# A change to a kernel

A Trainium2 kernel in Tile. Each change is traced through the code before it is run; then its result is given, and at the end why.

## The inputs

From the reference program:

~~~python
kernel_name = 'mk_conv_preact_d4_conv_nchw1024_54e504'
~~~

The reference program's inputs, by name, type and shape:

~~~text
x: float32 [1, 1024, 64, 64]
L0_conv_log_A: float32 [64]
L0_conv_dt_w: float32 [1, 64]
L0_conv_dt_b: float32 [1]
L0_conv_ln_w: float32 [64, 64]
L0_conv_ln_b: float32 [64, 64]
L1_conv_weight: float32 [1024, 1024]
L1_conv_bias: float32 [1024, 1]
L2_conv_in_proj_w: float32 [3072, 1024]
L2_conv_in_proj_b: float32 [3072]
L2_conv_dw_w: float32 [1024, 1, 3]
L2_conv_dw_b: float32 [1024]
L2_conv_dbc_w: float32 [34, 1024]
L2_conv_dbc_b: float32 [34]
L2_conv_A_log: float32 [2, 8]
L2_conv_Dparam: float32 [2]
L2_conv_mobius: float32 [2, 4]
L2_conv_out_proj_w: float32 [1024, 1024]
L2_conv_out_proj_b: float32 [1024]
L3_conv_weight: float32 [1024, 1024]
L3_conv_bias: float32 [1024, 1]
~~~

## The kernel

This version passes the check below. Parts that the changes do not touch are left out, as marked.

~~~python
from contextlib import ExitStack
import numpy as np
import concourse.bass as bass
import concourse.tile as tile
from concourse import mybir
from concourse._compat import with_exitstack
F32 = mybir.dt.float32
BF16 = mybir.dt.bfloat16
I32 = mybir.dt.int32
AF = mybir.ActivationFunctionType
ALU = mybir.AluOpType
AX = mybir.AxisListType
PSUM = bass.MemoryType.PSUM
DRAM = bass.MemoryType.DRAM
P = 128
C = 1024
HW = 64
N = HW * HW
CT = C // P
NB = 8
FB = N // NB
TPB = FB // P
NT = N // P
R = FB // HW
# ... lines 25 to 29 left out
LT = LC - S
NK = -(-N // LT)
# ... lines 32 to 36 left out
W1, WX, WR, WG, WO, W3 = range(6)
NW = 3
KH = CT // 2
OG = 2
NG = KH // OG
NP = NB // 2
QB = FB // 2
# ... lines 44 to 48 left out
HN = N // 2
T0 = HN // P
TR = HW // 2
TW = HW // T0
CH = 2
NPIECE = T0 // 4
_PAR = [("b1", CT), ("bin", OI), ("dww", 3 * CT), ("dwb", CT), ("bout", CT), ("b3", CT),
        ("logA", 2), ("lnw", NT), ("lnb", NT), ("dtw", T0), ("dtb", 1),
        ("Alog", S), ("D", 1), ("mob", 4 * HEADS), ("dbcb", HEADS * NF)]
_CST = [("ident", P), ("fold", LC), ("same", P), ("upto", LC), ("far", LC), ("eye", LC), ("eye8", S),
        ("spec", NF2), ("from", 1), ("to", NK), ("group", P), ("row", P),
        ("gx", NT), ("gy", NT), ("flip", 7)]
def _columns(spec):
    at, out = 0, {}
# ... lines 63 to 69 left out
def tile_net(ctx: ExitStack, tc: tile.TileContext, x, par_d, cst_d, w_d, w2_d, dbcw_d, out):
    nc = tc.nc
    const = ctx.enter_context(tc.tile_pool(name="const", bufs=1))
    psum = ctx.enter_context(tc.tile_pool(name="psum", bufs=2, space=PSUM))
    gemm = [None]
    def ps_tp(name):
        return psum.tile([P, FB], F32, tag="tp", name=name)
    dram = ctx.enter_context(tc.tile_pool(name="dram", bufs=1, space=DRAM))
    def ps_tile(tag, bufs, name):
        pool = psum if tag == "tp" else phase[0]
        return pool.tile([P, FB], F32, tag=tag, bufs=bufs, name=name)
    x0_d, x1_d, x2_d = (dram.tile([C, N], F32, name=f"x{i}_d") for i in range(3))
    s_d = [[[dram.tile([P, KH * OG * P], F32, name=f"s{m}_{g}_{i}_d") for i in range(4)]
            for g in range(NG)] for m in range(NW)]
    s2_d = {m: dram.tile([7, 7, P, 2 * QO], F32, name=f"s2_{m}_d") for m in (WG, WO, W3)}
    res_d = dram.tile([C, N], F32, name="res_d")
    tok_d = dram.tile([HEADS * N + NSPEC, DH + NF2], F32, name="tok_d")
    y_d = dram.tile([HEADS * N + P * NK, DH], F32, name="y_d")
# ... lines 88 to 93 left out
    def pcol(name, i, rows=P):
        at = PAR[name].start + i
        return par[:rows, at : at + 1]
    X = [None] * NB
    places = [2, 3, 0, 1]
    def load(nb, d):
        at = places.pop(0)
        places.append(at)
        X[nb] = image[:, :, at * FB : (at + 1) * FB]
        nc.sync.dma_start(X[nb], d[:, nb * FB : (nb + 1) * FB].rearrange("(ct p) n -> p ct n", p=P))
    def save(nb, d):
        nc.scalar.dma_start(d[:, nb * FB : (nb + 1) * FB].rearrange("(ct p) n -> p ct n", p=P), X[nb])
    small = ctx.enter_context(tc.tile_pool(name="small", bufs=2))
    images = ExitStack()
    xpool = images.enter_context(tc.tile_pool(name="xres", bufs=1))
    image = xpool.tile([P, CT, HN], F32, name="image")
    E_ = mybir.EngineType
    stats = const.tile([P, CT, NB, 6], F32, name="stats")
# ... lines 112 to 116 left out
    def finish_of(steps):
        while True:
            try:
                next(steps)
            except StopIteration as stop:
                return stop.value
    def rsqrt(v, n, name, rows=P):
        r = small.tile([P, CT], F32, tag="rs_r", name=f"{name}_r")[:rows, :n]
        t = small.tile([P, CT], F32, tag="rs_t", name=f"{name}_t")[:rows, :n]
# ... lines 126 to 132 left out
    def moments(name, ct0=0, n=CT):
        mv = small.tile([P, 2, CT], F32, tag="gn_mv", name=f"{name}_mv")
# ... lines 135 to 139 left out
    def norm_steps(name, mean, var, n=CT, layernorm=False):
        def tile_(what):
            return small.tile([P, CT], F32, tag=f"gn_{what}", name=f"{name}_{what}")[:, :n]
# ... lines 143 to 152 left out
        v, bias = tile_("v"), tile_("bias")
# ... lines 154 to 161 left out
        nc.vector.scalar_tensor_tensor(bias, centre, -1.0, scale, ALU.mult, ALU.mult)
        return scale, bias
    src = const.tile([P, NK], I32, name="src")
    dst_ = const.tile([P, NK], I32, name="dst")
    nc.vector.tensor_copy(src, cst[:, CST["from"]].to_broadcast([P, NK]))
    nc.vector.tensor_copy(dst_, cst[:, CST["to"]])
    diag = const.tile([P, LC], F32, name="diag")
    nc.vector.tensor_scalar(diag, cst[:, CST["eye"]], pcol("D", 0), None, ALU.mult)
    with tc.tile_pool(name="spec", bufs=1) as sp:
# ... lines 171 to 227 left out
    def sort_work():
        eng, bits = nc.vector, 7
        flip = cst[: HEADS * NT, CST["flip"]]
        def compare(t, new, bit):
# ... lines 232 to 234 left out
            rows, _, w = t.shape
# ... lines 236 to 256 left out
        def turn_over(t, new):
            rows, _, w = t.shape
# ... lines 259 to 263 left out
            nc.scalar.copy(new.rearrange("p c w -> p (c w)"), pt[:w, : 2 * rows])
# ... lines 265 to 294 left out
        for h in range(HEADS):
            r0, full = h * LC + S, (NK - 1) * LT
            perm = perm_d[h * N : (h + 1) * N]
            for idx in (src, dst_):
                nc.gpsimd.dma_start(idx[r0 : r0 + LT, : NK - 1],
                                  perm[:full].rearrange("(k r) o -> r (k o)", r=LT))
                nc.gpsimd.dma_start(idx[r0 : r0 + N - full, NK - 1 :], perm[full:])
    coming = [None]
    def sort_on(quiet, n=2):
        for _ in range(n):
            was = coming[0]
            if was is None or (was == "compare" and not quiet):
                return
            coming[0] = next(order, None)
            if "turn" in (was, coming[0]):
                return
    def pause(n, first=None):
        yield first
        for _ in range(n - 1):
            yield
    def sum_weights(m, pool, dma, parts=2, lag=(0, 0)):
        half = KH * OG * P // parts
        for g, at in ((g, slice(i * half, (i + 1) * half)) for g in range(NG) for i in range(parts)):
            def t(name, src=None):
                w = pool.tile([P, half], F32, tag=f"s_{name}", name=f"s{m}_{g}_{name}_{at.start}", bufs=1)
                if src is not None:
# ... lines 321 to 333 left out
    def sum_weights2(m, pool, dma, width=P, lag=(0, 0)):
# ... lines 335 to 337 left out
        for c in range(2 * QO // width):
            at = slice(c * width, (c + 1) * width)
            w = pool.tile([P, 7, 4, width], F32, tag="s2", name=f"s2_{m}_{c}", bufs=1)
# ... lines 341 to 359 left out
    mean0 = const.tile([P, CT], F32, name="mean0")
    sum0 = const.tile([P, CT, 2 * NPIECE], F32, name="sum0")
    sq0 = const.tile([P, CT, 2 * NPIECE], F32, name="sq0")
    with tc.issue_after(exp_ln.ins), tc.tile_pool(name="l0x", bufs=2) as lx, \
            tc.tile_pool(name="l0x2", bufs=1) as lx2, \
            tc.tile_pool(name="wsum0", bufs=1, side="right") as wsum0, \
            tc.tile_pool(name="l0", bufs=2) as l0, tc.tile_pool(name="ps0", bufs=2, space=PSUM) as ps0, \
            tc.manual_schedule(engines={E_.DVE, E_.Activation, E_.Pool, E_.PE, E_.SP}):
        NU, NI = CT // CH * 2, CT // CH * 2 * NPIECE
# ... lines 369 to 390 left out
        for t in range(T0):
            nc.gpsimd.tensor_scalar(dtm[:, t, :], cst[:, CST["row"]], pcol("dtw", t), None, ALU.mult)
# ... lines 393 to 395 left out
        nmean0 = l0.tile([P, CT], F32, name="nmean0", bufs=1)
        make_scores()
        def unit_stats(u, some):
            c, h = divmod(u, 2)
            for j in some:
                k, i = divmod(j, 4)
                nc.vector.bn_stats(stats[:, c * CH + k, 4 * h + i, :], half(u)[:, k, i * FB : (i + 1) * FB])
# ... lines 403 to 410 left out
        def normalize(n):
            u, j = divmod(n, 4)
            q, k = divmod(j, CH)
            scale, bias = norms[u // 2]
            xn[n] = l0.tile([P, 2, TR, HW // 4], F32, tag=f"xn{k}", name=f"xn{n}")
            part = half(u)[:, k, :].rearrange("p (r a g w) -> p a g r w", r=TR, a=2, g=2)[:, q]
            nc.scalar.activation(xn[n], part, AF.Identity, bias=bias[:, k : k + 1], scale=scale[:, k : k + 1])
# ... lines 418 to 420 left out
        def turn_in(i, share):
            u, g = divmod(i, NPIECE)
            XT[i] = l0.tile([P, 4, CH * P], F32, tag="xt", name=f"xt{i}", bufs=10)
            for b in range(2):
                pt = ps_tp(f"xpt{i}_{b}")
# ... lines 426 to 430 left out
                for j in range(2):
                    at = (u % 2) * T0 + 4 * g + 2 * b + j
                    to, ps = XT[i][:, 2 * b + j, :], pt[:, j * CH * P : (j + 1) * CH * P]
                    if 2 * b + j in share:
                        nc.vector.tensor_scalar(to, ps, pcol("lnw", at), pcol("lnb", at), ALU.mult, ALU.add)
                    else:
                        nc.scalar.activation(to, ps, AF.Identity, bias=pcol("lnb", at), scale=pcol("lnw", at))
        def row_dt(i):
            u, g = divmod(i, NPIECE)
            if g == 0:
                PD[u] = ps0.tile([P, FB], F32, tag="pd", name=f"pd{u}")
# ... lines 442 to 444 left out
        def decay(u, step):
            if step == 0:
# ... lines 447 to 450 left out
                nc.scalar.activation(e, v, AF.Abs, bias=pcol("dtb", 0))
                nc.scalar.activation(e, e, AF.Exp, scale=-1.0)
                nc.scalar.activation(m, v, AF.Relu, bias=pcol("dtb", 0))
                nc.scalar.activation(e, e, AF.Ln, bias=1.0)
# ... lines 455 to 457 left out
            else:
                A[u] = ps0.tile([P, FB], F32, tag="a", name=f"a{u}")
# ... lines 460 to 473 left out
        def turn_back(i):
            PB[i] = []
            for k in range(CH):
                pb = ps0.tile([P, 4, P], F32, tag="pb", name=f"pb{i}_{k}")
                for j in range(4):
                    nc.tensor.transpose(pb[:, j, :], XT[i][:, j, k * P : (k + 1) * P], ident)
                PB[i].append(pb)
        def add_up(i):
            u, g = divmod(i, NPIECE)
            c, h = divmod(u, 2)
            for k in range(CH):
                part = half(u)[:, k, :].rearrange("p (r g q j) -> p g r q j", r=TR, g=4, q=4)[:, g]
                at = h * NPIECE + g
                ps = PB[i][k].rearrange("p j (r q) -> p r q j", r=TR)
                nc.vector.scalar_tensor_tensor(part, ps, 1.0, part, ALU.mult, ALU.add,
                                               accum_out=sum0[:, c * CH + k, at : at + 1])
        def squares(u, j, g=None):
# ... lines 491 to 493 left out
            junk = l0.tile([P, HN // 2], BF16, tag="junk", name=f"junk{u}_{j}_{g}", bufs=1)
            if g is None:
                part, at = half(u)[:, k, q * HN // 2 : (q + 1) * HN // 2], h * NPIECE + q
            else:
                part = half(u)[:, k, :].rearrange("p (r w) -> p r w", r=TR)[:, :, 16 * g : 16 * g + 16]
                at = h * NPIECE + g
                junk = junk[:, :FB].rearrange("p (r w) -> p r w", r=TR)
            nc.scalar.activation(junk, part, AF.Square, bias=nmean0[:, ct : ct + 1], accum_out=sq0[:, ct, at : at + 1])
        sums = (None for m in (W1, WX) for _ in sum_weights(m, wsum0, nc.gpsimd, lag=(1, 0)))
# ... lines 503 to 534 left out
        chain = iter(())
        for i in range(NI):
# ... lines 537 to 566 left out
            next(chain, None)
# ... lines 568 to 576 left out
            next(sums, None)
        for _ in sums:
# ... lines 579 to 582 left out
        mean1 = const.tile([P, CT], F32, name="mean1")
        var1 = const.tile([P, CT], F32, name="var1")
        off = l0.tile([P, CT], F32, name="off", bufs=1)
# ... lines 586 to 591 left out
    for nb in range(NB // 2, NB):
        X[nb] = image[:, :, (nb - NB // 2) * FB : (nb - NB // 2 + 1) * FB]
    one_step = ExitStack()
    wpool = one_step.enter_context(tc.tile_pool(name="wts", bufs=5, reuse_waits="tile"))
    gemm.append(one_step.enter_context(tc.tile_pool(name="gemm", bufs=2, space=PSUM)))
    bpool = one_step.enter_context(tc.tile_pool(name="bsets", bufs=KH, reuse_waits="tile"))
    turn_ = [0]
    def b_tile(name, k, pair):
        return bpool.tile([P, FB], F32, tag=name, name=f"{name}_{pair}_{k}")
    def b_sets(B, make, first=False, eng=None):
        def plain(name, row, col):
            B[name] = []
            for k in range(KH):
                t = b_tile(name, k, B["name"])
                make(t, row * KH + k, col)
                B[name].append(t)
        def comb(name, one, two, ks, eng):
            if name not in B:
                B[name] = [b_tile(name, k, B["name"]) for k in range(KH)]
            for k in ks:
                eng.tensor_tensor(B[name][k], B[one][k], B[two][k], ALU.subtract)
        slow = nc.vector if first else eng or nc.gpsimd
        plain("b21", 1, 0)
        yield
        plain("b11", 0, 0)
        yield
        plain("b22", 1, 1)
        yield
        plain("t1", 0, 1)
        comb("t1", "t1", "b11", range(KH), nc.vector)
        yield
        comb("t2", "b22", "t1", range(KH), slow)
        yield
        for name, one, two in (("t3", "t2", "b11"), ("t4", "b21", "t2")):
            for ks in ((0, 1), (2, 3)):
                comb(name, one, two, ks, eng or nc.gpsimd)
                yield
    def weights(m, g, i):
        w = wpool.tile([P, KH, OG * P], F32, tag="w", name=f"w{m}_{g}_{i}")
        d = w_d[m, g, (0, 1, 3)[i]] if i < 3 else s_d[m][g][i - 3]
        with tc.issue_after(last_keep.ins):
            nc.sync.dma_start(w, d.rearrange("p (k o) -> p k o", k=KH))
        return w
    def multiply(m, B, put, add, fine=False):
        for g in range(NG):
            one, two = ("A", "B") if turn_[0] == 0 else ("B", "A")
            turn_[0] ^= 1
            def banks(tag, what):
                return [gemm[-1].tile([P, FB], F32, tag=tag, name=f"mm{what}_{m}_{B['name']}_{g}_{i}")
                        for i in range(OG)]
            def product(to, i, name, fresh):
                w = weights(m, g, i)
                for o in range(OG):
                    for k in range(KH):
                        nc.tensor.matmul(to[o], w[:, k, o * P : (o + 1) * P], B[name][k],
                                         start=(fresh and k == 0), stop=(k == KH - 1),
                                         skip_group_check=True)
                    if fine and o == 0:
                        yield True
            def out(fn, row, col, ps):
                for o in range(OG):
                    fn(row * KH + g * OG + o, col, ps[o])
            b = banks(two, 2)
            yield from product(b, 1, "b21", True)
            out(put, 0, 0, b)
            yield
            a = banks(one, 1)
            yield from product(a, 0, "b11", True)
            out(add, 0, 0, a)
            yield
            b = banks(two, 3)
            yield from product(b, 6, "b22", True)
            out(put, 0, 1, b)
            yield
            yield from product(a, 4, "t2", False)
            out(put, 1, 0, a)
            yield
            b = banks(two, 7)
            yield from product(b, 5, "t3", True)
            out(put, 1, 1, b)
            yield
            yield from product(a, 3, "t1", False)
            out(add, 0, 1, a)
            out(add, 1, 1, a)
            yield
# ... lines 677 to 683 stand in the diff
                if before is not None:
                    before(pairs[i])
# ... lines 686 to 694 stand in the diff
            left = 7 * NG * len(mats)
            for m in mats:
                for half in multiply(m, B, lambda o, c, ps: put(m, o, 2 * pair + c, ps),
                                     lambda o, c, ps: add(m, o, 2 * pair + c, ps), fine):
                    if half:
                        yield True
                        continue
                    if tell:
                        yield False
                    left -= 1
                    next(steps if left < 5 else late, None)
# ... lines 706 to 712 stand in the diff
            sc, bi = scale[:, ct : ct + 1], bias[:, ct : ct + 1]
            nc.scalar.activation(t, X[nb][:, ct, :], AF.Identity, bias=bi, scale=sc)
        return make
    def pointwise(name, m, bias_name, order, src, dst):
        norm = finish_of(norm_steps(f"gn{name}", mean1, var1))
        def before(pair):
            for nb in (2 * pair, 2 * pair + 1):
                if X[nb] is None:
                    load(nb, src)
        def put(m, o, nb, ps):
            part = X[nb][:, o, :]
            nc.vector.scalar_tensor_tensor(part, ps, pcol(bias_name, o), part, ALU.add, ALU.add)
        def add(m, o, nb, ps):
            part = X[nb][:, o, :]
            nc.vector.tensor_tensor(part, ps, part, ALU.add)
            take_stats(nb, o)
        def after(pair):
            for nb in (2 * pair, 2 * pair + 1):
                save(nb, dst)
        yield from run(order, [m], normed(norm), put, add, before, after)
    sum_pool = tc.tile_pool(name="sums", bufs=1, side="right")
    sum1 = sum_pool.__enter__()
    def forget(pairs):
        for pair in pairs:
            X[2 * pair] = X[2 * pair + 1] = None
    EARLY, LATE = [0, 1], [2, 3]
    forget(EARLY)
    order = sort_work()
    coming[0] = next(order)
    sums = (busy for f in (sum_weights(WR, sum1, nc.scalar, lag=(1, 1)),
                               sum_weights2(WG, sum1, nc.scalar, lag=(1, 1))) for busy in f)
    with tc.manual_schedule(engines={E_.DVE, E_.PE, E_.Pool, E_.Activation}):
        for i, _ in enumerate(pointwise("l1", W1, "b1", [3, 2] + EARLY, x0_d, x1_d)):
            busy = next(sums, None) if i % 14 < 13 else None
            sort_on(not busy and 3 < i % 14 < 13)
        for _ in sums:
            pass
    sum_pool.__exit__(None, None, None)
    norm2 = group_norm("gn2")
    def before2(pair):
# ... lines 753 to 758 stand in the diff
        both = pa.tile([P, CT, NV], F32, name="both", bufs=1)
        row = pa2.tile([P, 2 * TPB + 1, HEADS, NF2], F32, name="row", bufs=1)
        carry = pa.tile([P, CT, 2], F32, name="carry", bufs=1)
        end = pa.tile([P, CT], F32, name="end", bufs=1)
        xs, done, accs = {}, {}, {}
        dbcb = par[:, PAR["dbcb"]]
        def tok_rows(t0, q, n, c0, h):
            return tok_d[h * N + t0 : h * N + t0 + q * P, c0 : c0 + n].rearrange("(q p) c -> p q c", p=P)
        def conv(o, nb):
            side = nb % 2
            xo = xs[o]
            n = f"{o}_{nb}"
            cv = psa.tile([P, FB], F32, tag="cv", name=f"cvp{n}", bufs=2)
            if side == 1:
                nc.vector.tensor_copy(carry[:, o, :], xo[:, 2 * FB :])
            at = side * FB
            nc.scalar.activation(cv, xo[:, at : at + FB], AF.Identity, bias=pcol("dwb", o),
                                 scale=pcol("dww", 3 * o))
            for t in (1, 2):
                nc.vector.scalar_tensor_tensor(cv, xo[:, at + t : at + t + FB], pcol("dww", 3 * o + t), cv,
                                               ALU.mult, ALU.add)
            if nb == NB - 1:
                e = end[:, o : o + 1]
                nc.vector.tensor_scalar(e, xo[:, 2 * FB : 2 * FB + 1], pcol("dww", 3 * o), pcol("dwb", o),
                                        ALU.mult, ALU.add)
                nc.vector.scalar_tensor_tensor(e, xo[:, 2 * FB + 1 :], pcol("dww", 3 * o + 1), e,
                                               ALU.mult, ALU.add)
            return o, nb, cv
        def turn(o, nb, cv):
            pair, side = divmod(nb, 2)
            h, c0 = o // KH, (o % KH) * P
            t0 = nb * FB - 1
            n = f"{o}_{nb}"
            xt = pa.tile([P, TPB, NV], F32, tag="xt", name=f"l2xt{n}", bufs=3)
            for q0 in (0, 2):
                pt = ps_tp(f"l2pt{n}_{q0}")[:, : 2 * NV]
                for q in range(2):
                    nc.tensor.matmul(pt[:, q * NV : (q + 1) * NV], cv[:, (q0 + q) * P : (q0 + q + 1) * P],
                                     both[:, o, :], start=True, stop=True)
                nc.scalar.copy(xt[:, q0 : q0 + 2, :].rearrange("p q c -> p (q c)"), pt)
            if pair not in accs:
                accs[pair] = pa.tile([P, 2 * TPB + 1, HEADS * NF], F32, tag="acc", name=f"acc{pair}", bufs=2)
            acc = accs[pair][:, side * TPB : (side + 1) * TPB, :]
            old = acc if nb in done else dbcb.unsqueeze(1).to_broadcast([P, TPB, HEADS * NF])
            done[nb] = True
            nc.gpsimd.tensor_tensor(acc, xt[:, :, P:], old, ALU.add)
            xt = xt[:, :, :P]
            if nb == 0:
                nc.sync.dma_start(tok_d[h * N : h * N + P - 1, c0 : c0 + P], xt[1:, 0, :])
                nc.sync.dma_start(tok_rows(t0 + P, TPB - 1, P, c0, h), xt[:, 1:, :])
            else:
                nc.sync.dma_start(tok_rows(t0, TPB, P, c0, h), xt)
        def put2a(m, o, nb, ps):
            pair, side = divmod(nb, 2)
            if side == 0:
                xs[o] = pa.tile([P, 2 + 2 * FB], F32, tag="xs", name=f"xs{o}_{pair}", bufs=4)
                if pair == 0:
                    nc.vector.memset(xs[o][:, :2], 0.0)
                else:
                    nc.vector.tensor_copy(xs[o][:, :2], carry[:, o, :])
            nc.scalar.copy(xs[o][:, 2 + side * FB : 2 + (side + 1) * FB], ps)
        CONVS = 2
        have, ready, due, due2, due3 = set(), [], [], [], []
        def add2a(m, o, nb, ps):
            pair, side = divmod(nb, 2)
            part = xs[o][:, 2 + side * FB : 2 + (side + 1) * FB]
            nc.vector.tensor_tensor(part, ps, part, ALU.add)
            nc.scalar.activation(part, part, AF.Silu, bias=pcol("bin", o))
            have.add((o, nb))
            if side == 0:
                ready.append((o, nb))
                if (o, nb + 1) in have:
                    ready.append((o, nb + 1))
            elif (o, nb - 1) in have:
                ready.append((o, nb))
        def follow():
# ... lines 835 to 838 left out
            due2[:] = []
            for o, nb, ps in made:
                cv = pa.tile([P, FB], F32, tag="cv", name=f"cv{o}_{nb}", bufs=4)
                nc.scalar.activation(cv, ps, AF.Silu)
                due2.append((o, nb, cv))
            due[:] = ready[:CONVS]
            del ready[:CONVS]
        def finish(pair):
            n = 2 * TPB
            yield
            acc = accs[pair].rearrange("p b (h f) -> p b h f", h=HEADS)
            if pair == NP - 1:
                nc.vector.memset(acc[:, n], 0.0)
                nc.scalar.activation(end, end, AF.Silu)
                pe = ps_tp("end_pt")
                nc.tensor.transpose(pe[:CT, :P], end, ident)
                et = pa.tile([CT, P], F32, name="end_t", bufs=1)
                nc.scalar.copy(et, pe[:CT, :P])
                for h in range(HEADS):
                    nc.sync.dma_start(tok_d[h * N + N - 1 : h * N + N, :DH].rearrange("a (b c) -> (a b) c", c=P),
                                      et[h * KH : (h + 1) * KH, :])
                pz = ps_tp("end_dbc")
                for o in range(CT):
                    nc.tensor.matmul(pz[:1, : HEADS * NF], end[:, o : o + 1], both[:, o, P:], start=(o == 0), stop=(o == CT - 1))
                nc.vector.tensor_tensor(accs[pair][:1, n], pz[:1, : HEADS * NF], dbcb[:1], ALU.add)
                n += 1
            def t(name):
                w = pa.tile([P, 2 * TPB + 1, HEADS], F32, tag=f"sp_{name}", name=f"sp_{name}{pair}", bufs=1)
                return w[:, :n]
            f = acc[:, :n]
            v, m, e, u, d = t("v"), t("m"), t("e"), t("u"), t("d")
            nc.vector.tensor_copy(v, f[:, :, :, 0])
            nc.vector.tensor_scalar(m, v, 0.0, None, ALU.max)
            nc.scalar.activation(e, v, AF.Abs)
            nc.scalar.activation(e, e, AF.Exp, scale=-1.0)
            nc.vector.tensor_scalar(u, e, 1.0, None, ALU.add)
            nc.vector.tensor_scalar(d, u, -1.0, None, ALU.add)
            nc.vector.tensor_tensor(d, e, d, ALU.subtract)
            nc.vector.reciprocal(v, u)
            nc.vector.tensor_tensor(d, d, v, ALU.mult)
            nc.scalar.activation(u, u, AF.Ln)
            nc.vector.tensor_tensor(u, u, d, ALU.add)
            nc.vector.tensor_tensor(u, u, m, ALU.add)
            nc.vector.tensor_copy(row[:, :n, :, HS], u)
            t0 = pair * 2 * FB - 1
            for h in range(HEADS):
                nc.vector.tensor_tensor(row[:, :n, h, h * S : (h + 1) * S], f[:, :, h, 1 : 1 + S],
                                        u[:, :, h].unsqueeze(2).to_broadcast([P, n, S]), ALU.mult)
                c0 = (2 * HEADS + h) * S
                nc.vector.tensor_copy(row[:, :n, h, c0 : c0 + S], f[:, :, h, 1 + S :])
                if pair == 0:
                    nc.sync.dma_start(tok_d[h * N : h * N + P - 1, DH:], row[1:, 0, h, :])
                    nc.sync.dma_start(tok_rows(t0 + P, 2 * TPB - 1, NF2, DH, h), row[:, 1 : 2 * TPB, h, :])
                else:
                    nc.sync.dma_start(tok_rows(t0, 2 * TPB, NF2, DH, h), row[:, : 2 * TPB, h, :])
                if n > 2 * TPB:
                    nc.sync.dma_start(tok_d[h * N + N - 1 : h * N + N, DH:], row[:1, 2 * TPB, h, :])
        forget(LATE)
        with tc.manual_schedule(engines={E_.DVE, E_.PE, E_.Pool, E_.Activation}):
            nc.sync.dma_start(both[:, :, P:], dbcw_d)
            nc.gpsimd.tensor_copy(both[:, :, :P], ident.unsqueeze(1).to_broadcast([P, CT, P]))
            nc.gpsimd.memset(row, 0.0)
            ends, i = iter(()), -1
            for half in run(EARLY + LATE, [WX], normed(norm2), put2a, add2a, before2,
                            last_eng=nc.vector, fine=True, tell=True):
                if half:
                    if due3:
                        turn(*due3.pop(0))
                elif half is False:
                    follow()
                if half is not None:
                    continue
                i += 1
                if i > 14 and i % 14 == 4:
                    ends = finish(i // 14 - 1)
                next(ends, None)
# ... lines 915 to 926 stand in the diff
        for g in (*G2, *B2[0], *B2[1]):
# ... lines 928 to 947 stand in the diff
            nc.gpsimd.indirect_dma_start(
                out=g[:, :], out_offset=None, in_=tok_d[:, :],
                in_offset=bass.IndirectOffsetOnAxis(ap=src[:, k : k + 1], axis=0),
            )
        def step_sums(k):
            steps_[k] = ds = pb.tile([P, LC], F32, tag="ds", name=f"ds{k}")
            nc.scalar.activation(ds, cst[:, CST["upto"]], AF.Identity, scale=rows[k][:, DH + HS : DH + HS + 1])
        def turn_rows(k):
            pr = ps_tp(f"pr{k}")
            R, BC, D = pr[:, :LC], pr[:BW, LC : LC + P + LC], pr[:, 2 * LC + P : 3 * LC + P]
            nc.tensor.matmul(BC, rows[k][:, DH + NF2 - BW :], turn, start=True, stop=True)
            nc.tensor.matmul(R, cst[:, CST["same"]], steps_.pop(k), start=True, stop=True)
            return R, BC, D
        def spread_decay(k, R, BC, D):
            bts, cd = B2[k % 2]
            cts = pb.tile([HS, LC], F32, tag="cts", name=f"cts{k}")
            nc.vector.tensor_copy(cts, BC[64 + 2 * HS : 64 + 3 * HS, P:])
            nc.vector.tensor_copy(bts[:HS], BC[64 : 64 + HS, :P])
            nc.gpsimd.tensor_tensor(cd[:HS], cts.unsqueeze(1).to_broadcast([HS, S, LC]),
                                    eye8.unsqueeze(2).to_broadcast([HS, S, LC]), ALU.mult)
            cj = pb.tile([P, 1], F32, tag="cj", name=f"cj{k}")
            nc.vector.scalar_tensor_tensor(D, R, 1.0, cst[:, CST["eye"]], ALU.mult, ALU.mult,
                                           accum_out=cj)
            nc.vector.scalar_tensor_tensor(D, R, cj, cst[:, CST["far"]], ALU.subtract, ALU.max)
            E = decay_[k] = pb.tile([P, S, LC], F32, tag="E", name=f"E{k}")
            nc.vector.tensor_tensor(E, D.unsqueeze(1).to_broadcast([P, S, LC]),
                                    negA.unsqueeze(2).to_broadcast([P, S, LC]), ALU.mult)
        def cross(k):
            bts, cd = B2[k % 2]
            pg = psb.tile([P, FB], F32, tag="g", name=f"pg{k}")
            nc.tensor.matmul(pg, bts, cd.rearrange("p s t -> p (s t)"), start=True, stop=True)
            return pg
        def weigh(k, pg):
            E = decay_.pop(k)
            Ef = E.rearrange("p s t -> p (s t)")
            nc.vector.tensor_tensor(Ef, Ef, pg, ALU.mult)
            K = pg[:, :LC]
            nc.vector.tensor_reduce(K, E.rearrange("p s t -> p t s"), AX.X, ALU.add)
            for h in range(HEADS):
                at = slice(h * LC, (h + 1) * LC)
                nc.vector.tensor_tensor(G2[k % 2][at, at], K[at], diag[at], ALU.add)
        def apply(k):
            py = psb.tile([P, FB], F32, tag="y", name=f"py{k}")
            nc.tensor.matmul(py, G2[k % 2], rows.pop(k)[:, :DH], start=True, stop=True)
            if k + 1 < NK:
                for h in range(HEADS):
                    nc.scalar.copy(rows[k + 1][h * LC : h * LC + S, :DH], py[h * LC : h * LC + S])
            y = pb.tile([P, DH], F32, tag="y", name=f"y{k}")
            nc.scalar.copy(y, py)
            return y
        def scatter(k, y):
            nc.gpsimd.indirect_dma_start(
# ... lines 1000 to 1018 stand in the diff
            for k in range(-1, NK + 1):
                upto = first + (k + 2) * (total - first) // (NK + 2)
                turned = turn_rows(k + 1) if k + 1 < NK else None
                if k > 0:
                    weigh(k - 1, pgs.pop(k - 1))
                if turned is not None:
                    spread_decay(k + 1, *turned)
                if k + 2 < NK:
                    step_sums(k + 2)
                next_units(upto)
                y = apply(k - 1) if k > 0 else None
                if 0 <= k < NK:
                    pgs[k] = cross(k)
                if k + 1 < NK:
                    nc.scalar.activation(decay_[k + 1], decay_[k + 1], AF.Exp)
                if y is not None:
                    scatter(k - 1, y)
                if 3 < k + 4 < NK:
                    gather(k + 4)
                next_units(upto)
                next(sums, None)
                if len(silus) > 4 or k > NK - 4:
                    activate(4)
            while given < total:
                next_units(total)
            next(units, None)
            while silus:
# ... lines 1046 to 1051 stand in the diff
    xq = ctx.enter_context(tc.tile_pool(name="xq", bufs=4, reuse_waits="tile"))
    bq = ctx.enter_context(tc.tile_pool(name="bq", bufs=13, reuse_waits="tile"))
    tq = ctx.enter_context(tc.tile_pool(name="tq", bufs=2, reuse_waits="tile"))
    yq = ctx.enter_context(tc.tile_pool(name="yq", bufs=2, reuse_waits="tile"))
    pq = ctx.enter_context(tc.tile_pool(name="pq", bufs=2, space=PSUM))
    JOB, HALVES = 49, {"C": (0, 0), "Q": (1, 1), "V": (1, 0)}
    def two_steps(jobs, norm, src_d):
        at = {}
        held = {}
        inner = {}
        bank = {}
        def then(slot, f):
            at.setdefault(slot, []).append(f)
        def tile_of(j, name):
            if (j, name) not in held:
                held[j, name] = bq.tile([P, KH, FB], F32, tag="b", name=f"q{name}_{jobs[j][1]}_{jobs[j][2]}")
            return held[j, name]
        def piece(t, row, col):
            return t[:, 2 * row : 2 * row + 2, col * QB : (col + 1) * QB]
        def rows_of(d, row, nb, k0=0, n=KH):
            r0 = (row * KH + k0) * P
            return d[r0 : r0 + n * P, nb * FB : (nb + 1) * FB].rearrange("(k p) n -> p k n", p=P)
        def fetch(d, pair, row, col, key):
            held[key] = t = xq.tile([P, KH, FB], F32, tag="x", name="x" + "_".join(map(str, key)))
            nc.scalar.dma_start(t, rows_of(d, row, 2 * pair + col))
        def less(eng, to, a, b):
            eng.tensor_tensor(to, a, b, ALU.subtract)
        def fill(j, name, row, col, k):
            ct = row * KH + k
            nc.scalar.activation(tile_of(j, name)[:, k], held[j, "x", name][:, k], AF.Identity,
                                 bias=norm[1][:, ct : ct + 1], scale=norm[0][:, ct : ct + 1])
        def comb(j, to, a, b, k):
            less(nc.vector, tile_of(j, to)[:, k], tile_of(j, a)[:, k], tile_of(j, b)[:, k])
        def inner_sum(j, name, i):
            if i == 0:
                for r in range(2):
                    for c in range(2):
                        inner[j, name, f"b{r + 1}{c + 1}"] = piece(tile_of(j, name), r, c)
            t = f"t{i + 1}"
            inner[j, name, t] = tq.tile([P, 2, QB], F32, tag=t, name=f"{t}_{name}_{jobs[j][1]}_{jobs[j][2]}")
            a, b = (("b12", "b11"), ("b22", "t1"), ("t2", "b11"), ("b21", "t2"))[i]
            less(nc.gpsimd, inner[j, name, t], inner[j, name, a], inner[j, name, b])
        def gate(j, name, row, col, k, step):
            m, pair = jobs[j][1:]
            c = tile_of(j, name)
            if step == 0:
                nc.scalar.activation(c[:, k], c[:, k], AF.Silu, bias=pcol("bin", (m - WX) * CT + row * KH + k))
                nc.scalar.activation(c[:, k], c[:, k], AF.Silu)
            elif step == 1:
                pt = ps_tp(f"ypt{pair}_{name}{k}")
                for q in range(TPB):
                    nc.tensor.transpose(pt[:, q * P : (q + 1) * P],
                                        held[j, "y", name][:, q, k * P : (k + 1) * P], ident)
                nc.vector.tensor_tensor(c[:, k], c[:, k], pt, ALU.mult)
            else:
                nc.gpsimd.dma_start(c[:, k : k + 2], rows_of(res_d, row, 2 * pair + col, k, 2), accum_op=ALU.add)
        def load_y(j, name, row, col):
            held[j, "y", name] = t = yq.tile([P, TPB, DH], F32, tag="y", name=f"yq{jobs[j][2]}_{name}")
            nb = 2 * jobs[j][2] + col
            nc.scalar.dma_start(t, y_d[row * N + nb * FB : row * N + (nb + 1) * FB, :].rearrange(
                "(q p) c -> p q c", p=P))
        def quarter_stats(t, row, nb, k):
            nc.vector.bn_stats(stats[:, row * KH + k, nb, :], t[:, k])
        def plan(j):
            kind, m, pair = jobs[j]
            s0 = j * JOB
            final = j == len(jobs) - 1
            order = ORDER_B if kind == "out" else ORDER_A
            def on(slot, f, *a):
                then(s0 + slot, lambda: f(*a))
            if kind != "out":
                for name, row, col, slot, when in (("b11", 0, 0, -25, -14), ("b12", 0, 1, -14, -3),
                                                   ("b21", 1, 0, -10, -1), ("b22", 1, 1, 1, 8)):
                    on(slot, fetch, src_d, pair, row, col, (j, "x", name))
                    for k in range(KH):
                        on(when + k, fill, j, name, row, col, k)
                late = [(1, "t1", "b12", "b11"), (9, "t2", "b22", "t1"), (13, "t3", "t2", "b11"), (27, "t4", "b21", "t2")]
# ... lines 1129 to 1180 left out
            for name, row, col, when in done:
                nb = 2 * pair + col
                if quick:
                    first = {"C": 8, "Q": 30, "V": 37, "Z": 48}[name] if kind == "last" else min(when.values()) - 12
                    on(first, fetch, src_d, pair, row, col, (j, "x", name))
                for k, slot in when.items():
                    o = row * KH + k
                    def one(name=name, nb=nb, row=row, k=k, o=o):
                        c = tile_of(j, name)[:, k]
                        if kind == "last":
                            x = held[j, "x", name][:, k]
                            nc.vector.scalar_tensor_tensor(c, c, pcol("b3", o), x, ALU.add, ALU.add)
                            return
                        nc.scalar.activation(c, c, AF.Silu, bias=pcol("bout", o))
# ... lines 1195 to 1198 left out
                    if kind == "last":
                        on(slot + (0 if final else 2), lambda name=name, nb=nb, k=k, o=o: (
                            nc.sync if final else nc.scalar).dma_start(
                                out[o * P : (o + 1) * P, nb * FB : (nb + 1) * FB], tile_of(j, name)[:, k]))
# ... lines 1203 to 1217 left out
        def emit(j, outer, kind, row, col, ps):
# ... lines 1219 to 1221 left out
            if outer in fresh:
                to = piece(tile_of(j, fresh[outer]), row, col)
                if kind == "put":
                    nc.scalar.copy(to, ps)
                else:
                    nc.vector.tensor_tensor(to, ps, to, ALU.add)
            elif kind == "put" and outer in ("P2", "P7"):
                to = piece(tile_of(j, "C" if outer == "P2" else "V"), row, col)
                nc.vector.tensor_tensor(to, ps, piece(tile_of(j, "Z"), row, col), ALU.add)
            else:
                to = piece(tile_of(j, {"P2": "C", "P6": "Z", "P7": "V", "P4": "V", "P3": "Z"}[outer]), row, col)
                nc.vector.tensor_tensor(to, ps, to, ALU.add)
        def product(j, outer, name):
            _, m, pair = jobs[j]
            (a, block), (b, operand) = SIDES[outer], SIDES[name]
            w = wq.tile([P, 2, QO], F32, tag="w", name=f"wq{m}_{pair}_{outer}{name}")
# ... lines 1238 to 1245 left out
            if new:
                bank[j, outer, tag] = pq.tile([P, OG, QB], F32, tag=tag, name=f"q{m}_{pair}_{outer}{name}")
            ps = bank[j, outer, tag]
            for o in range(OG):
                for k in range(2):
                    nc.tensor.matmul(ps[:, o, :], w[:, k, o * P : (o + 1) * P], rhs[:, k, :],
                                     start=(new and o == 0 and k == 0), stop=(k == 1), skip_group_check=True)
            for kind, row, col in {"P1": [("put", 0, 0)], "P2": [("add", 0, 0)], "P6": [("put", 1, 0)],
                                   "P7": [("put", 1, 1)], "P5": [("put", 0, 1), ("add", 1, 1)],
                                   "P4": [("add", 1, 0)], "P3": [("add", 0, 1)]}[name]:
                emit(j, outer, kind, row, col, ps)
# ... lines 1257 to 1259 left out
        for slot in range(min(at), max(max(at), end + 6) + 1):
# ... lines 1261 to 1269 left out
    with tc.manual_schedule(engines={E_.DVE, E_.PE, E_.Pool, E_.Activation}):
        two_steps([job for pair in range(NP) for job in (("gate", WG, pair), ("out", WO, pair))], norm2, x1_d)
    norm3 = group_norm("gn3")
    with tc.manual_schedule(engines={E_.DVE, E_.PE, E_.Pool, E_.Activation}):
        two_steps([("last", W3, pair) for pair in range(NP)], norm3, x2_d)
# ... lines 1275 to 1282 left out
def _constants():
# ... lines 1284 to 1290 left out
    c[:, CST["upto"]] = (t < S) | (r <= t)
# ... lines 1292 to 1298 left out
    c[:, CST["to"]] = HEADS * N + np.arange(NK)[None, :] * P + p
# ... lines 1300 to 1309 left out
def kernel(**inputs):
# ... lines 1311 to 1319 left out
    par[:, PAR["bin"]] = cols(g["L2_conv_in_proj_b"])
    par[:, PAR["dww"]] = g["L2_conv_dw_w"].reshape(CT, P, 3).transpose(1, 0, 2).reshape(P, 3 * CT)
# ... lines 1322 to 1335 left out
    def halves(w):
        v = w.reshape(2, NG, OG * P, 2, KH, P)
        return v.transpose(1, 0, 3, 5, 4, 2).reshape(NG, 4, P, KH * OG * P)
# ... lines 1339 to 1341 left out
    arrays = {
# ... lines 1343 to 1348 left out
        "dbcw": g["L2_conv_dbc_w"].T.reshape(CT, P, HEADS * NF).transpose(1, 0, 2),
# ... lines 1350 to 1358 left out
~~~

## The check

Each version is built for the chip and then run in the instruction-level simulator with its race detector on. The run must end, and the outputs must be finite and agree with the reference within bounds. A version can fail by a data race, a semaphore race, a deadlock, NaN or inf, wrong values, a read of memory that it has not written, or a refusal by the build. The simulator fills memory that was never written with NaN and refuses most reads of bytes that still belong to an earlier tile. Tile gives a tile its slot at its first write; tiles of one tag take their slots in the order in which the code first writes them, while other ready work may be reordered; a deadlock over slots is found when the kernel is built. The race detector takes semaphore waits and drains, with what follows from them, as order. Queue order serves between TensorE's matmuls and transposes, except in the row-tile case below; on another engine it does not order a compute instruction's write after an earlier compute instruction's read, whatever the distance. It also counts as data races, when nothing orders them, two engines on one PSUM bank and 32-partition quadrant, reads included; two matmuls from different row tiles of one tiling mode into one bank and quadrant; and two Pool instructions in which different Q7 cores both read or both write the same 16 partitions, the cores being counted from each operand's start partition. A wait on an engine's compute instruction covers its earlier compute instructions. Most reads of SBUF or PSUM bytes last written under another tensor's name are refused, padding included.

## Change 1, to the kernel above

~~~diff
--- before.py
+++ after.py
@@ -677,7 +677,8 @@
             yield from product(b, 2, "t4", False)
             out(add, 1, 0, b)
             yield
-    def run(pairs, mats, make, put, add, before=None, after=None, last_eng=None, fine=False, tell=False):
+    last_B = [None]
+    def run(pairs, mats, make, put, add, before=None, after=None, last_eng=None, fine=False, tell=False, B=None):
         def sets(i):
             B = {"name": f"{mats[0]}_{pairs[i]}"}
             def steps():
@@ -686,9 +687,12 @@
                 yield from b_sets(B, lambda t, ct, col: make(t, ct, 2 * pairs[i] + col), first=(i == 0),
                                   eng=last_eng if i == len(pairs) - 1 else None)
             return B, steps()
-        B, steps = sets(0)
-        for _ in range(5):
-            next(steps)
+        if B is None:
+            B, steps = sets(0)
+            for _ in range(5):
+                next(steps)
+        else:
+            steps = iter(())
         for i, pair in enumerate(pairs):
             late = steps
             nxt, steps = sets(i + 1) if i + 1 < len(pairs) else (None, iter(()))
@@ -706,7 +710,7 @@
                     yield
             if after is not None:
                 after(pair)
-            B = nxt
+            last_B[0], B = B, nxt
     def normed(norm):
         scale, bias = norm
         def make(t, ct, nb, eng=[0]):
@@ -753,6 +757,22 @@
         for nb in (2 * pair, 2 * pair + 1):
             if X[nb] is None:
                 load(nb, x1_d)
+    rg_pool = tc.tile_pool(name="l2r", bufs=2)
+    rg_pools = [rg_pool.__enter__()]
+    part, silus = {}, []
+    def put2b(m, o, nb, ps):
+        part[o, nb] = rg_pools[-1].tile([P, FB], F32, tag="rg", name=f"rg{o}_{nb}")
+        nc.scalar.copy(part[o, nb], ps)
+    def add2b(m, o, nb, ps):
+        r = part.pop((o, nb))
+        nc.vector.tensor_tensor(r, ps, r, ALU.add)
+        silus.append((o, nb, r))
+    def activate(n):
+        for o, nb, r in silus[:n]:
+            nc.scalar.activation(r, r, AF.Silu, bias=pcol("bin", CT + o))
+        for o, nb, r in silus[:n]:
+            nc.sync.dma_start(res_d[o * P : (o + 1) * P, nb * FB : (nb + 1) * FB], r)
+        del silus[:n]
     with tc.tile_pool(name="l2a", bufs=2) as pa, tc.tile_pool(name="l2a2", bufs=1) as pa2, \
             tc.tile_pool(name="ps2a", bufs=1, space=PSUM) as psa:
         NV = P + HEADS * NF
@@ -915,12 +935,24 @@
                 sort_on(3 < i % 14 < 13 or i > 44)
             while coming[0] is not None:
                 sort_on(True)
+            forget(EARLY)
+            units = run([3, 2] + EARLY, [WR], normed(norm2), put2b, add2b, before2, fine=True, B=last_B[0])
+            total, first, given = NP * 2 * NG * 7, 11, 0
+            def next_units(upto):
+                nonlocal given
+                if given < upto:
+                    given += 1
+                    next(units, None)
             while ready or due or due2 or due3:
                 follow()
+                for _ in range(2):
+                    next_units(6)
+                activate(len(silus))
             for _ in finish(NP - 1):
                 pass
-    with tc.tile_pool(name="l2r", bufs=9) as prg, tc.tile_pool(name="l2g", bufs=5) as pgat, tc.tile_pool(name="l2b", bufs=2) as pb, tc.tile_pool(name="l2h", bufs=1) as ph, \
+    with tc.tile_pool(name="l2r2", bufs=8) as prg, tc.tile_pool(name="l2g", bufs=5) as pgat, tc.tile_pool(name="l2b", bufs=2) as pb, tc.tile_pool(name="l2h", bufs=1) as ph, \
             tc.tile_pool(name="ps2b", bufs=1, space=PSUM) as psb:
+        rg_pools.append(prg)
         G2 = [ph.tile([P, P], F32, name=f"G{i}") for i in range(2)]
         B2 = [(ph.tile([MW, P], F32, name=f"bts{i}"), ph.tile([MW, S, LC], F32, name=f"cd{i}"))
               for i in range(2)]
@@ -928,20 +960,6 @@
             nc.gpsimd.memset(g, 0.0)
         eye8 = cst[: HEADS * S, CST["eye8"]]
         turn = cst[:, CST["ident"].start : CST["fold"].stop]
-        part, silus = {}, []
-        def put2b(m, o, nb, ps):
-            part[o, nb] = prg.tile([P, FB], F32, tag="rg", name=f"rg{o}_{nb}")
-            nc.scalar.copy(part[o, nb], ps)
-        def add2b(m, o, nb, ps):
-            r = part.pop((o, nb))
-            nc.vector.tensor_tensor(r, ps, r, ALU.add)
-            silus.append((o, nb, r))
-        def activate(n):
-            for o, nb, r in silus[:n]:
-                nc.scalar.activation(r, r, AF.Silu, bias=pcol("bin", CT + o))
-            for o, nb, r in silus[:n]:
-                nc.sync.dma_start(res_d[o * P : (o + 1) * P, nb * FB : (nb + 1) * FB], r)
-            del silus[:n]
         rows, decay_, steps_ = {}, {}, {}
         def gather(k):
             rows[k] = g = pgat.tile([P, DH + NF2], F32, tag="g", name=f"g{k}")
@@ -1000,19 +1018,11 @@
                 out=y_d[:, :], out_offset=bass.IndirectOffsetOnAxis(ap=dst_[:, k : k + 1], axis=0),
                 in_=y[:, :], in_offset=None,
             )
-        forget(EARLY)
-        units = run(LATE + EARLY, [WR], normed(norm2), put2b, add2b, before2, fine=True)
-        total, first, given = NP * 2 * NG * 7, 11, 0
         sums = (None for m in (WO, W3) for _ in sum_weights2(m, ph, nc.sync, 64))
-        def next_units(upto):
-            nonlocal given
-            if given < upto:
-                given += 1
-                next(units, None)
         pgs = {}
         with tc.manual_schedule(engines={E_.DVE, E_.PE, E_.Pool, E_.Activation}):
             while given < first:
-                next_units(first)
+                next_units(total)
             for k in range(4):
                 gather(k)
             step_sums(0)
@@ -1046,6 +1056,7 @@
                 activate(4)
             for _ in sums:
                 pass
+    rg_pool.__exit__(None, None, None)
     one_step.close()
     images.close()
     wq = ctx.enter_context(tc.tile_pool(name="wq", bufs=10, reuse_waits="tile"))
~~~

### Trace

1. The hunks in order.
 - `run` gains a `B=None` argument, and `last_B` keeps the operand sets of the last pair. This touches `bpool` tags b21, b11, b22 and t1..t4, with `bufs=KH`.
 - At its start `run` either builds `sets(0)` or takes the given `B` with `steps = iter(())`.
 - At the end of each pair, `last_B[0], B = B, nxt`.
 - Pool `l2r` (2 slots of tag "rg", 2 KiB per partition each) is opened before `l2a`. `put2b`, `add2b` and `activate` move up, and `put2b` takes its tile from `rg_pools[-1]`.
 - At the end of phase l2a, `units` is created with order `[3, 2] + EARLY`. The drain loop runs up to 6 units and `activate(len(silus))`.
 - Pool `l2r` with 9 slots becomes `l2r2` with 8 and is appended to `rg_pools`.
 - The old definitions go, and the prelude uses `next_units(total)`.
 - `rg_pool.__exit__` comes before `one_step.close()`.

2. Reused sets. Does `last_B[0]` hold pair 3 of WX, fully built? WX runs `EARLY + LATE` = 0, 1, 2, 3. Its generator is exhausted by the `for half in run(...)` loop, so the final assignment stores the set named `1_3`. Its products used every name, t4 included, so all seven groups are written. Each tag has 4 slots and 4 tiles per pair, so pair 3 stays resident until `sets(1)` writes the same tags. Both runs use `normed(norm2)` on x1, so the values are the wanted ones. Closed.

3. Overwriting B too early. `next(steps if left < 5 else late, None)` starts pair 2's sets once `left` reaches 4 of 14, while pair 3's later products are still being issued. Does b21 of pair 2 overwrite b21 of pair 3 before its reads? With `left` = 4 the tenth product has just been issued. In g = 1 (products 8 to 14) b21 is product 8, b11 is 9, b22 is 10, t2 is 11, t3 is 12, t1 is 13 and t4 is 14. The steps write b21 after product 10, b11 after 11, b22 after 12, t1 after 13 and t2 after 14. Each write follows its last read. Closed.

4. X slots. After l1, X0, X1 sit at image positions 2, 3 and X2, X3 at 0, 1. WX loads X4, X5 to 2, 3 and X6, X7 to 0, 1. `forget(EARLY)` clears X0..X3. Pair 3 reads no X, because `put2b` and `add2b` do not use it. Pair 2 reads X4, X5, still in place. Pair 0 then loads to 2, 3 after pair 2's plain steps, and pair 1 to 0, 1. The positions match the new order. Closed.

5. Python scope and pool nesting. `given` is a local of `tile_net`, so `nonlocal given` binds. `l2r` opens before `l2a` and closes after the l2b pools, in stack order. SBUF growth is 4 KiB in l2a and 2 KiB in l2b. The totals cannot be formed from the printed lines.

6. Unit numbering. With `fine=True` each product gives a yield after its o = 0 half and one after its outputs, so outputs fall on even units. Per g:
 - u2 puts A (two tiles).
 - u4 adds A to `silus`.
 - u6 puts B, u8 puts C, u10 puts D.
 - u12 adds B and D (4 entries).
 - u14 adds C (2 entries).
 The total is 4·2·2·7 = 112, equal to `total`.

7. How many trips does the drain loop make? Part of `follow` is left out, but `due[:] = ready[:CONVS]` is printed. The last WX product adds nb 6 for two o, and since nb 7 is already in `have`, four entries enter `ready`. The `follow()` after it moves two to `due`. One trip is certain. That trip turns `due` into `due2`, so a second is certain, and the two entries left in `ready` give a third.
 - Trip 1: u1, u2; A in l2r; nothing to activate.
 - Trip 2: u3, u4; `activate(2)` issues the Silu and the DMA for A.
 - Trip 3: u5, u6; B takes the two l2r slots once A's DMAs have read them. Those were issued earlier, so there is no cycle here.

8. Prelude of l2b: u7..u11 run with `rg_pools[-1]` now `l2r2`. u8 gives C (live 2) and u10 gives D (live 4). Nothing in the prelude activates. `silus` is empty.

9. Is `l2r2` with 8 slots enough in the k loop? The only emptying there is `if len(silus) > 4 or k > NK - 4: activate(4)`, and `next_units` runs at most two units per k.
 - u12: `silus` = B, B, D, D = 4. The test 4 > 4 is false.
 - u14: C, C added, 6. `activate(4)` issues B and D. C, C remain; live in l2r2 is 2.
 - u16: A' of g = 1, live 4.
 - u18: `silus` = C, C, A', A' = 4. Again not above 4.
 - u20: B', live 6. u22: C', live 8.
 - u24: D' asks for two more slots: 10 live against 8.
 
10. Could another release help at u24? The next growth of `silus` is at u26, after D'. The alternative `k > NK - 4` needs a late k. With S·LC = FB and two heads of LC rows on 128 partitions, LC = 64, S = 8, LT = 56 and NK = 74. `upto` = 11 + (k+2)·101//76 reaches 24 at k = 8, far from 71. B' and C' are still awaiting `add2b`, and the pending C and A' have neither Silu nor store issued.

11. Can the order bend? The put of D' is `nc.scalar.copy(part[o, nb], ps)`, and the Silu activations that would free C and A' are also on Activation. That engine is listed in this phase's `manual_schedule`, so code order holds. The first D' copy waits for a slot whose release depends on a Silu behind it. That is a cycle over slots.

12. Check against the earlier arrangement. There A was not flushed early: u4 left 2, u12 made 6 and `activate(4)` left 2, and u14 made 4. Then u18 made 6 and left 2, and the live count at D was 2 + 6 = 8, within 9. The early flush of A shifts the phase of the `> 4` test, so four entries idle through B', C' and D' and the peak becomes 10. Even the old 9 slots would be short.

13. Does the result depend on the trip count? Two certain trips already flush A. With only two, B would come from `l2r2` in l2b and `silus` would evolve identically, reaching the same jam at u24.

14. Other places: the PSUM tags of `gemm` are unchanged, and the rg operands are SBUF tiles on Vector and Activation, which are legal. The order of the res_d stores is immaterial, since each block is stored once.

15. Weighing: operand reuse, the X positions and pool nesting close. The slot shortage in `l2r2` at the second half of the first WR pair holds on every schedule, because one in-order Activation stream carries both the waiting copy and the releasing Silu. The forecast is a slot deadlock found at build.

Verdict before the run: it deadlocks (chance of passing: 5 in 100).

### Result

The version deadlocked.

~~~text
DeadlockException: Deadlock detected!
Tile s2_4_3_7327 (needed by I-7328, InstDMACopy from kernel.py::342) is waiting for a slot of tag 's2' of pool 'l2h' (bufs=1); all of that tag's slots are held by s2_4_2_7093.
Tile rg6_7_7144 (needed by I-7145, InstTensorCopy from kernel.py::765) is waiting for a slot of tag 'rg' of pool 'l2r2' (bufs=8); all of that tag's slots are held by rg2_6_6835, rg2_7_6980, rg3_6_6837, rg3_7_6982, rg4_6_6631, rg5_6_6633, rg6_6_7065, rg7_6_7067.
Tile w2_0_4_7612 (needed by I-7613, InstDMACopy from kernel.py::633) is waiting for a slot of tag 'w' of pool 'wts' (bufs=5); all of that tag's slots are held by w2_0_0_7461, w2_0_1_7360, w2_0_6_7515, w2_1_2_7291, w2_1_3_7178.
If the tiles on a line above must be live at the same time, raise bufs= for their tag or give some of them another tag.
  line 1366, in kernel: with tile.TileContext(nc) as tc:
~~~

## Trying a fix

Steps 9 to 12 found this. The message's rg6_7 is D' at u24; the eight holders in l2r2 are C (rg4_6, rg5_6), A' (rg2_6, rg3_6), B' (rg2_7, rg3_7) and C' (rg6_6, rg7_6). `len(silus) > 4` leaves C and A' unflushed.

~~~diff
--- before.py
+++ after.py
@@ -1048,5 +1048,5 @@
                 next_units(upto)
                 next(sums, None)
-                if len(silus) > 4 or k > NK - 4:
+                if len(silus) > 3 or k > NK - 4:
                     activate(4)
             while given < total:
~~~

B and D now flush after u12, C and A' after u18, so B', C' and D' bring l2r2 to 6 live tiles against 8. The pattern repeats each g, and at most two units run between tests. The waits on s2 and w should end with the blocked Activation copy. Risks left are space, with 4 KiB more in l2a and 2 KiB in l2b, and a hidden second fault in the overlap at the phase's end; both look small. Chance of passing: 82 in 100.

The patched version passed the check.

The run confirms that the build now orders all instructions and that the outputs agree; the patched version was not run on a chip. The patch cures the fault: four pending tiles no longer sit through the next three puts. Every part of the change stays, and only the moment of some flushes moves. The space risk did not come true in this kernel. The live count of 6 was reasoned, not measured.

## Why change 1 failed

A tile takes its slot at its first write and, when all slots of its tag are held, needs an earlier tile of the tag released; on an engine in `manual_schedule`, a copy that waits for a slot also holds back the Silu behind it. Both come from the check's slot rule and the printed code. Before the change no flush preceded unit 12, so the pending list peaked at 6, fell back to 2, and 9 slots sufficed.

On a chip. The build stops while the instructions are being ordered, so no program exists and nothing reaches a chip.

The trace in hindsight. The forecast before the first run was right. Steps 9 to 11 decided it and hold. The unit count holds too: `upto` is 22 at k = 7 and 24 at k = 8. Step 7 leaned on `follow`, partly left out; the failing run agrees with the early flush, since with A still pending at unit 12 the flush at unit 18 would have taken C, and rg4_6 and rg5_6 would not stand among the holders. The doubt on space in step 5 is settled for the patched version, which builds and passes. The case of exactly two drain trips in step 13, and the 9 slots in step 12, were not run.

To carry over. When a change moves a flush or the start of a pipelined producer, rerun the pending-list length against its threshold, unit by unit, and compare pending plus unfinished tiles with `bufs`. A list that rests exactly at the threshold holds its slots.
